# Modulated projection, causal convolution, state-space scan, leaky gate and GRU

A Trainium2 kernel in raw Bass, and a series of changes to it. Each change is traced through the code, then its result is given.

The kernel keeps one instruction stream per engine inside `nc.Block()` and orders them only with hand-placed semaphores. The sync engine loads `x`, the filters and all weights but `l0` and sends the output chunks; the PE transposes `x` in eight 512-column slabs, applies `l0`, then runs the Toeplitz convolution and the `ws`, `wp_b`, `wp_c` and `wo` projections over four windows of 32 time steps. The Scalar engine evaluates the activations, the Vector engine does the elementwise work and the state scan, and GpSimd builds constants and takes a share of the products. The eight PSUM banks are reused from phase to phase through the tables `BANK_U`, `BANK_B`, `BANK_C` and `BANK_Y`, so each new PE write must come after the last Scalar or Vector read of its bank. Six lead steps of the leaky layer run ahead of a paired chunk loop in which that layer, the GRU and the output projection advance together.

## The inputs

The reference program's inputs, by name, type and shape:

~~~text
x: float32 [32, 128, 128]
cond_1024: float32 [32, 128]
L0_cond_weight: float32 [128, 128]
L1_cond_conv_b: float32 [128]
L1_cond_Wp: float32 [128, 128]
L1_cond_bp: float32 [128]
L1_cond_Ws: float32 [128, 64]
L1_cond_bs: float32 [64]
L1_cond_A_log: float32 [64]
L1_cond_dt_log: float32 [64]
L1_cond_Wo: float32 [64, 128]
L1_cond_bo: float32 [128]
L2_cond_W: float32 [128, 256]
L2_cond_b: float32 [128]
L2_cond_alpha: float32 [128]
L3_cond_Wxz: float32 [128, 128]
L3_cond_bxz: float32 [128]
L3_cond_Whz: float32 [128, 128]
L3_cond_bhz: float32 [128]
L3_cond_Wxr: float32 [128, 128]
L3_cond_bxr: float32 [128]
L3_cond_Whr: float32 [128, 128]
L3_cond_bhr: float32 [128]
L3_cond_Wxh: float32 [128, 128]
L3_cond_bxh: float32 [128]
L3_cond_Whh: float32 [128, 128]
L3_cond_bhh: float32 [128]
L3_cond_Whq: float32 [128, 128]
L3_cond_bhq: float32 [128]
~~~

## The kernel

This version passes the check below. Parts that the changes do not touch are left out, as marked.

~~~python
import concourse.bass as bass
from concourse import mybir
from contextlib import ExitStack
BATCH = 32
TIME = 128
CH = 128
N_STATE = 64
COLS = TIME * BATCH
STEPS = 4
CHUNK = STEPS * BATCH
CHUNKS = TIME // STEPS
BANK = 512
SLABS = COLS // BANK
BLOCK = 32
WINDOWS = TIME // BLOCK
WCOLS = BLOCK * BATCH
GROUPS = CH // BLOCK
ROWLEN = 2 * BLOCK
HALF_B = BATCH // 2
HALF_T = TIME // 2
FIRST_WEIGHTS = 4
LEAD = 6
EPS = 1e-8
WEIGHTS = ["l0", "ws", "wp_b", "wp_c", "wo", "l2_h", "l2_z",
           "hr", "hz", "hh", "xr", "xz", "xh", "hq"]
VECTORS = ["conv_b", "bp_b", "bp_c", "bs", "bo", "a_log", "dt_log", "l2_b", "alpha",
           "bxr", "bhr", "bxz", "bhz", "bxh", "bhh"]
def build(nc, x, cond, weights, vectors, bhq, out):
    f32 = mybir.dt.float32
    ACT = mybir.ActivationFunctionType
    ALU = mybir.AluOpType
    ctx = ExitStack()
    with ctx:
        def sb(name, shape):
            return ctx.enter_context(nc.sbuf_tensor(name, shape, f32))
        def sem(name):
            return ctx.enter_context(nc.semaphore(name))
# ... lines 38 to 93 left out
        filt_dram = nc.dram_tensor("filt_dram", [(CH + 1) * ROWLEN], f32, kind="Internal")
        ps = ctx.enter_context(nc.psum_tensor("ps", [128, 8, BANK], f32))
# ... lines 96 to 100 left out
        SMALL = 7
        PROJ_B = 2
        BANK_U = [4, 5, 6, 7]
        BANK_B = [4, 5, 0, 1]
        BANK_C = [6, 7, 2, 3]
        BANK_Y = [(4, 5), (0, 1), (1, 3), (5, 7)]
        def w(name):
            return w_sb[:, WEIGHTS.index(name), :]
        def vec(name):
            k = VECTORS.index(name)
            return v_sb[:, k:k + 1]
        dt = soft[:, TIME * HALF_B + 1:TIME * HALF_B + 2]
        SOFT_AD = slice(TIME * HALF_B, TIME * HALF_B + 2)
        ZERO_DVE = 12
        XS_DVE = 4
        ADD_POOL = 2
        def wait_x1(engine, j):
            if j == 0:
                engine.wait_ge(x1_pool_done, ADD_POOL)
            else:
                engine.wait_ge(x1_done, 2 * (j + 1) - ADD_POOL)
        def win(j):
            return slice(j * BANK, (j + 1) * BANK)
        def bcast(t, n):
            return t[:, :].rearrange("p (o b) -> p o b", o=1).to_broadcast([CH, n, BATCH])
        def tb(t, lo, n):
            return t[:, lo:lo + n].rearrange("p (t b) -> p t b", b=BATCH)
        ld_cond, ld_w0, ld_w, ld_w_rest, ld_v, ld_bhq = (
            sem(n) for n in ("ld_cond", "ld_w0", "ld_w", "ld_w_rest", "ld_v", "ld_bhq"))
        ld_x = [sem("ld_x_first_half"), sem("ld_x_second_half")]
        st_filt, ld_toep = sem("st_filt"), sem("ld_toep")
        toep_zero_dve, toep_zero_pool = sem("toep_zero_dve"), sem("toep_zero_pool")
        const_ready = sem("const_ready")
        cond_turned = sem("cond_turned")
        filt_done = sem("filt_done")
        ys_done, sq_done = sem("ys_done"), sem("sq_done")
        norm_mm, norm_in, norm_root, norm_step = (
            sem(n) for n in ("norm_mm", "norm_in", "norm_root", "norm_step"))
        x_turned, xT_done, xs_done, xs_pool_done, l0_mm, l0_scaled, x1_done, x1_pool_done = (
            sem(n) for n in ("x_turned", "xT_done", "xs_done", "xs_pool_done", "l0_mm", "l0_scaled", "x1_done",
                             "x1_pool_done"))
        win_done, conv_mm, conv_copied, conv_done = (
            sem(n) for n in ("win_done", "conv_mm", "conv_copied", "conv_done"))
        pb_mm, pb_done = sem("pb_mm"), sem("pb_done")
        relu_done, abs_act_done, abs_dve_done, tanh_done, log_done, soft_done = (
            sem(n) for n in ("relu_done", "abs_act_done", "abs_dve_done", "tanh_done", "log_done", "soft_done"))
        decay_step, ad_relu, ad_abs, ad_tanh, ad_log = (
            sem(n) for n in ("decay_step", "ad_relu", "ad_abs", "ad_tanh", "ad_log"))
        u_mm, b_mm, c_mm, u_done = sem("u_mm"), sem("b_mm"), sem("c_mm"), sem("u_done")
        c_done = sem("c_done")
        carry_done = sem("carry_done")
        drive_done, scan_done, gated_done, y_mm, x2_done = (
            sem(n) for n in ("drive_done", "scan_done", "gated_done", "y_mm", "x2_done"))
        vec_done = sem("vec_done")
        pre_g, pre_sig, pre_gx, pre_s, pre_h = (
# ... lines 156 to 162 left out
                             "s_done"))
        x3_done, y_ready, y_done = sem("x3_done"), sem("y_ready"), sem("y_done")
        out_sent = [sem("out_sent_even"), sem("out_sent_odd")]
        out_v = out.rearrange("b (c s) d -> c s b d", s=STEPS)
        block = ctx.enter_context(nc.Block())
        @block.sync
        def _(sp_eng):
            sp_eng.dma_start(cond_nat[:, :], cond).then_inc(ld_cond, 16)
            x_v = x.rearrange("b (c s) d -> s b c d", s=STEPS)
            hc = CHUNKS // 2
            def load_x(half):
                for s in range(STEPS):
                    sp_eng.dma_start(x_nat[s * BATCH:(s + 1) * BATCH, half * hc:(half + 1) * hc, :],
                                     x_v[s, :, half * hc:(half + 1) * hc, :]).then_inc(ld_x[half], 16)
            load_x(0)
            sp_eng.wait_ge(filt_done, 2)
            sp_eng.dma_start(filt_dram[0:CH * ROWLEN].rearrange("(d m) -> d m", m=ROWLEN),
                             filt[:, :]).then_inc(st_filt, 16)
            sp_eng.dma_start(filt_dram[CH * ROWLEN:(CH + 1) * ROWLEN].rearrange("(o m) -> o m", o=1),
                             filt_end[:, :]).then_inc(st_filt, 16)
            load_x(1)
            sp_eng.dma_start(w_sb[:, 1:FIRST_WEIGHTS, :],
                             weights[:, 1:FIRST_WEIGHTS, :]).then_inc(ld_w, 16)
            sp_eng.wait_ge(st_filt, 32)
            sp_eng.wait_ge(toep_zero_dve, 1)
            sp_eng.wait_ge(toep_zero_pool, 1)
            for g in range(GROUPS):
                src = bass.AP(filt_dram, g * BLOCK * ROWLEN,
                              [[1, BLOCK], [ROWLEN, BLOCK], [BLOCK, 2], [1, BLOCK]])
                rows = slice(g * BLOCK, (g + 1) * BLOCK)
                sp_eng.dma_start(toep[rows, :, :, rows], src).then_inc(ld_toep, 16)
            sp_eng.dma_start(w_sb[:, FIRST_WEIGHTS:, :],
                             weights[:, FIRST_WEIGHTS:, :]).then_inc(ld_w_rest, 16)
            sp_eng.dma_start(bhq_rows[:, :], bhq.rearrange("(o n) -> o n", o=1)
                             .to_broadcast([128, CH])).then_inc(ld_bhq, 16)
            def send(pair, par, c):
                sp_eng.wait_ge(y_done, c + 1)
                sp_eng.dma_start(out_v[bass.ds(c, 1), :, :, :].rearrange("o s b d -> (o s) b d"),
                                 y_sb[:, par, :]).then_inc(out_sent[par], 16)
            with sp_eng.Fori(0, CHUNKS // 2) as pair:
                send(pair, 0, pair * 2)
                send(pair, 1, pair * 2 + 1)
            for par in range(2):
                sp_eng.wait_ge(out_sent[par], 16 * (CHUNKS // 2 + par))
        @block.gpsimd
        def _(pool):
            nc.gpsimd.memset(ident[:, :], 0.0).then_inc(const_ready, 1)
            nc.gpsimd.memset(flip[:, :], 0.0).then_inc(const_ready, 1)
            pool.wait_ge(const_ready, 2)
            nc.gpsimd.affine_select(out=ident[:, :], in_=ident[:, :], compare_op=ALU.not_equal,
                                    fill=1.0, base=0, pattern=[[-1, 128]],
                                    channel_multiplier=1).then_inc(const_ready, 1)
            nc.gpsimd.affine_select(out=flip[:, :], in_=flip[:, :], compare_op=ALU.not_equal,
                                    fill=1.0, base=1 - BATCH, pattern=[[1, BATCH]],
                                    channel_multiplier=1).then_inc(const_ready, 1)
            nc.gpsimd.memset(ones[:, :], 1.0).then_inc(const_ready, 1)
            nc.gpsimd.memset(filt[:, :], 0.0).then_inc(const_ready, 1)
            nc.gpsimd.memset(filt_end[:, :], 0.0).then_inc(const_ready, 1)
            nc.gpsimd.memset(half[:, :], 0.5).then_inc(const_ready, 1)
            nc.gpsimd.memset(decay_t[:, :, :], 1.0).then_inc(const_ready, 1)
            pool.wait_ge(const_ready, 9)
            nc.gpsimd.memset(decay_t[:, :, 0:1], 0.0).then_inc(const_ready, 1)
            nc.gpsimd.memset(toep[:, ZERO_DVE:, :, :], 0.0).then_inc(toep_zero_pool, 1)
            for q in range(ADD_POOL):
                cols = slice(q * BANK, (q + 1) * BANK)
                pool.wait_ge(l0_scaled, q + 1)
                nc.gpsimd.tensor_tensor(x1[:, cols], x1[:, cols], xT[:, cols],
                                        ALU.add).then_inc(x1_pool_done, 1)
            pool.wait_ge(ys_done, 2)
            for q in range(XS_DVE, SLABS):
                pool.wait_ge(xT_done, q + 1)
                nc.gpsimd.tensor_tensor(tb(xs, q * BANK, BANK), tb(xT, q * BANK, BANK),
                                        bcast(ysT, BANK // BATCH), ALU.mult).then_inc(xs_pool_done, 1)
        @block.scalar
        def _(act):
            act.dma_start(w_sb[:, 0, :], weights[:, 0, :]).then_inc(ld_w0, 16)
            act.dma_start(v_sb[:, :], vectors).then_inc(ld_v, 16)
            act.wait_ge(norm_in, 1)
            nc.scalar.activation(norm[:, 1, :], norm[:, 0, :], ACT.Sqrt).then_inc(norm_root, 1)
            k_log = VECTORS.index("a_log")
            log_pair = v_sb[:, k_log:k_log + 2]
            def decay_parts():
                nc.scalar.activation(soft[:, SOFT_AD], log_pair, ACT.Relu).then_inc(ad_relu, 1)
                nc.scalar.activation(log_in[:, SOFT_AD], log_pair, ACT.Abs).then_inc(ad_abs, 1)
                act.wait_ge(ad_abs, 1)
                nc.scalar.activation(log_in[:, SOFT_AD], log_in[:, SOFT_AD], ACT.Tanh,
                                     scale=0.5).then_inc(ad_tanh, 1)
                act.wait_ge(ad_tanh, 1)
                nc.scalar.activation(log_in[:, SOFT_AD], log_in[:, SOFT_AD], ACT.Ln,
                                     scale=0.5, bias=half[:, 0:1]).then_inc(ad_log, 1)
                nc.scalar.activation(warm[:, :], half[:, :], ACT.Tanh)
            def copy_u(j):
                act.wait_ge(u_mm, j + 1)
                nc.scalar.activation(u_sb[:, win(j)], ps[:, BANK_U[j], :], ACT.Identity,
                                     bias=vec("bs")).then_inc(u_done, 1)
            act.wait_ge(const_ready, 8)
            act.wait_ge(ld_v, 16)
            for q in range(SLABS):
                act.wait_ge(x_turned, q + 1)
                nc.scalar.activation(xT[:, q * BANK:(q + 1) * BANK], ps[:, q % 2, :],
                                     ACT.Copy).then_inc(xT_done, 1)
                if q == SLABS // 2 + 2:
                    copy_u(0)
# ... lines 266 to 268 left out
            def tanh_b(j):
                act.wait_ge(b_mm, j + 1)
                nc.scalar.activation(log_in[:, win(j)], ps[:, BANK_B[j], :], ACT.Tanh,
                                     bias=proj_b[:, 2:3], scale=0.5).then_inc(tanh_done, 1)
            def log_b(j):
                if j == 0:
                    act.wait_ge(abs_act_done, 1)
                else:
                    act.wait_ge(abs_dve_done, j)
                nc.scalar.activation(log_in[:, win(j)], log_in[:, win(j)], ACT.Ln,
                                     scale=0.5, bias=half[:, 0:1]).then_inc(log_done, 1)
            def tanh_c(j):
                act.wait_ge(c_mm, j + 1)
                nc.scalar.activation(gate_c[:, j * BLOCK:(j + 1) * BLOCK, :], ps[:, BANK_C[j], :]
                                     .rearrange("p (t b) -> p t b", b=HALF_B), ACT.Tanh,
                                     bias=proj_b[:, 1:2]).then_inc(c_done, 1)
            def lead_step(t):
                act.wait_ge(pre_g, t + 1)
                nc.scalar.activation(g_sb[:, :], ps_g[:, (t % STEPS) * BATCH:(t % STEPS + 1) * BATCH],
                                     ACT.Tanh, scale=0.5).then_inc(pre_sig, 1)
                act.wait_ge(pre_s, t + 1)
                nc.scalar.activation(h2[:, t // STEPS % 2, t % STEPS, :], s_sb[:, :],
                                     ACT.Tanh, scale=0.5).then_inc(pre_h, 1)
            for bank in range(SLABS):
                act.wait_ge(conv_mm, bank + 1)
                nc.scalar.activation(xs[:, bank * BANK:(bank + 1) * BANK], ps[:, bank, :],
                                     ACT.Copy).then_inc(conv_copied, 1)
            act.wait_ge(pb_done, 3)
            for j in range(WINDOWS):
                tanh_b(j)
                if j == 1:
                    act.wait_ge(tanh_done, 1)
                    nc.scalar.activation(log_in[:, win(0)], log_in[:, win(0)],
                                         ACT.Abs).then_inc(abs_act_done, 1)
            for j in range(WINDOWS):
                log_b(j)
            for j in range(WINDOWS):
                tanh_c(j)
            for t in range(LEAD):
                lead_step(t)
            def gates(n, k8, l2):
                par, k = k8 // STEPS, k8 % STEPS
                here = slice(k * BATCH, (k + 1) * BATCH)
                k2 = (k8 + LEAD) % STEPS
                act.wait_ge(r_ready, n)
                nc.scalar.activation(r_sb[:, :], ps_r[par][:, here], ACT.Tanh,
                                     scale=0.5).then_inc(r_sig, 1)
                act.wait_ge(z_ready, n)
                nc.scalar.activation(z_sb[:, :], ps_z[par][:, here], ACT.Tanh,
                                     scale=0.5).then_inc(z_sig, 1)
                if l2:
                    act.wait_ge(g_ready, n)
                    nc.scalar.activation(g_sb[:, :], ps_g[:, k2 * BATCH:(k2 + 1) * BATCH],
                                         ACT.Tanh, scale=0.5).then_inc(g_sig, 1)
            def candidate(n, k8, l2):
                par, k = k8 // STEPS, k8 % STEPS
                here = slice(k * BATCH, (k + 1) * BATCH)
                par2, k2 = (k8 + LEAD) // STEPS % 2, (k8 + LEAD) % STEPS
                act.wait_ge(c_ready, n)
                nc.scalar.activation(cand_sb[:, :], ps_c[par][:, here], ACT.Tanh).then_inc(c_tanh, 1)
                if l2:
                    act.wait_ge(s_done, n)
                    nc.scalar.activation(h2[:, par2, k2, :], s_sb[:, :], ACT.Tanh,
                                         scale=0.5).then_inc(h2_done, 1)
# ... lines 333 to 344 left out
        def _(dve):
# ... lines 346 to 376 left out
            def finish_x1(q):
                lo = q * BANK
                dve.wait_ge(l0_mm, q + 1)
                nc.vector.tensor_tensor(tb(x1, lo, BANK), ps[:, 2 + q % 2, :]
                                        .rearrange("p (t b) -> p t b", b=BATCH),
                                        bcast(dmod, slab_t), ALU.mult).then_inc(l0_scaled, 1)
                dve.wait_ge(l0_scaled, q + 1)
                if q >= ADD_POOL:
                    nc.vector.tensor_tensor(x1[:, lo:lo + BANK], x1[:, lo:lo + BANK],
                                            xT[:, lo:lo + BANK], ALU.add).then_inc(x1_done, 1)
            def window(j):
                wait_x1(dve, j)
                nc.vector.transpose(
                    x1_win[:, :, j, :].rearrange("p d b -> p b d"),
                    tb(x1, j * WCOLS, WCOLS)[:, ::-1, :].rearrange("p t b -> p b t")
                ).then_inc(win_done, 1)
            def scale_x(q):
                dve.wait_ge(xT_done, q + 1)
                nc.vector.tensor_tensor(tb(xs, q * BANK, BANK), tb(xT, q * BANK, BANK),
                                        bcast(ysT, slab_t), ALU.mult).then_inc(xs_done, 1)
            scale_x(0)
            for q in range(SLABS):
                if q + 1 < XS_DVE:
                    scale_x(q + 1)
                finish_x1(q)
                if q == 4:
                    window(0)
                if q == 6:
                    window(1)
            window(2)
            window(3)
            dve.wait_ge(ld_v, 16)
            dve.wait_ge(pb_mm, 2)
            nc.vector.tensor_tensor(proj_b[:, 0:1], ps[:, PROJ_B, 0:1], vec("bp_b"),
                                    ALU.add).then_inc(pb_done, 1)
            nc.vector.tensor_tensor(proj_b[:, 1:2], ps[:, PROJ_B, 1:2], vec("bp_c"),
                                    ALU.add).then_inc(pb_done, 1)
            dve.wait_ge(pb_done, 2)
            nc.vector.tensor_scalar(proj_b[:, 2:3], proj_b[:, 0:1], 0.5, None,
                                    ALU.mult).then_inc(pb_done, 1)
            dve.wait_ge(const_ready, 10)
            nc.vector.tensor_scalar(leak[:, :], vec("alpha"), -2.0, 2.0, ALU.mult,
                                    ALU.add).then_inc(vec_done, 1)
            for k, gate in enumerate(("r", "z", "h")):
                nc.vector.tensor_tensor(gbias[:, k:k + 1], vec("bx" + gate), vec("bh" + gate),
                                        ALU.add).then_inc(vec_done, 1)
            dve.wait_ge(vec_done, 4)
# ... lines 424 to 428 left out
            def turn_back(j):
                dve.wait_ge(conv_copied, SLABS)
                src = xs[:, :].rearrange("p (m j b) -> p j b m", j=WINDOWS, b=BATCH)
                nc.vector.transpose(tb(conv, j * WCOLS, WCOLS).rearrange("p t b -> p b t"),
                                    src[:, j, :, :]).then_inc(conv_done, 1)
            def abs_b(j):
                dve.wait_ge(tanh_done, j + 1)
                nc.vector.scalar_tensor_tensor(
                    out=log_in[:, win(j)], in0=log_in[:, win(j)], scalar=-1.0,
                    in1=log_in[:, win(j)], op0=ALU.mult, op1=ALU.max).then_inc(abs_dve_done, 1)
            def relu_b(j):
                dve.wait_ge(tanh_done, j + 1)
                nc.vector.tensor_scalar(soft[:, win(j)], ps[:, BANK_B[j], :], proj_b[:, 0:1], 0.0,
                                        ALU.add, ALU.max).then_inc(relu_done, 1)
            def half_cols(j):
                return slice(j % 2 * BLOCK, (j % 2 + 1) * BLOCK)
            def soft_window(j):
                dve.wait_ge(log_done, j + 1)
                dve.wait_ge(relu_done, j + 1)
                nc.vector.tensor_tensor(soft[:, win(j)], soft[:, win(j)], log_in[:, win(j)],
                                        ALU.subtract).then_inc(soft_done, 1)
            def drive_window(j):
                dve.wait_ge(soft_done, j + 2)
                dve.wait_ge(u_done, j + 1)
                nc.vector.tensor_tensor(
                    drive[:, j // 2, :, half_cols(j)].rearrange("p b t -> p t b"),
                    u_sb[:, win(j)].rearrange("p (t b) -> p t b", b=HALF_B),
                    soft[:, win(j)].rearrange("p (t b) -> p t b", b=HALF_B),
                    ALU.mult).then_inc(drive_done, 1)
            def scan(h):
                dve.wait_ge(drive_done, 2 * (h + 1))
                if h == 1:
                    nc.vector.scalar_tensor_tensor(
                        out=drive[:, 1, :, 0:1], in0=state[:, 0, :, HALF_T - 1:HALF_T],
                        scalar=dt_a[:, 1:2], in1=drive[:, 1, :, 0:1],
                        op0=ALU.mult, op1=ALU.add).then_inc(carry_done, 1)
                    dve.wait_ge(carry_done, 1)
                nc.vector.tensor_tensor_scan(state[:, h, :, :].rearrange("p b t -> p (b t)"),
                                             decay_t[:, :, :].rearrange("p b t -> p (b t)"),
                                             drive[:, h, :, :].rearrange("p b t -> p (b t)"),
                                             0.0, ALU.mult, ALU.add).then_inc(scan_done, 1)
            def gate_window(j):
                dve.wait_ge(c_done, j + 1)
                dve.wait_ge(scan_done, j // 2 + 1)
                nc.vector.scalar_tensor_tensor(
                    out=gated[:, j * BLOCK:(j + 1) * BLOCK, :],
                    in0=state[:, j // 2, :, half_cols(j)].rearrange("p b t -> p t b"),
                    scalar=dt, in1=gate_c[:, j * BLOCK:(j + 1) * BLOCK, :],
                    op0=ALU.mult, op1=ALU.mult).then_inc(gated_done, 1)
            def x2_window(j):
                dve.wait_ge(y_mm, j + 1)
                for hb in range(2):
                    cols = slice(hb * HALF_B, (hb + 1) * HALF_B)
                    nc.vector.scalar_tensor_tensor(
                        out=tb(x2, j * WCOLS, WCOLS)[:, :, cols],
                        in0=ps[:, BANK_Y[j][hb], :].rearrange("p (t b) -> p t b", b=HALF_B),
                        scalar=vec("bo"), in1=tb(x1, j * WCOLS, WCOLS)[:, :, cols],
                        op0=ALU.add, op1=ALU.add).then_inc(x2_done, 1)
            def lead_step(t):
                dve.wait_ge(pre_sig, t + 1)
                nc.vector.scalar_tensor_tensor(
                    out=gx_sb[:, :], in0=g_sb[:, :], scalar=1.0, in1=x2[:, t * BATCH:(t + 1) * BATCH],
                    op0=ALU.add, op1=ALU.mult).then_inc(pre_gx, 1)
                dve.wait_ge(pre_gx, t + 1)
                nc.vector.scalar_tensor_tensor(
                    out=s_sb[:, :], in0=h2[:, (t - 1) // STEPS % 2, (t - 1) % STEPS, :],
                    scalar=leak[:, :], in1=gx_sb[:, :], op0=ALU.mult, op1=ALU.add
                ).then_inc(pre_s, 1)
                if t % STEPS == STEPS - 1:
                    c = t // STEPS
                    dve.wait_ge(pre_h, t + 2)
                    nc.vector.tensor_tensor(x3[:, c % 2, :], x2[:, c * CHUNK:(c + 1) * CHUNK],
                                            h2[:, c % 2, :, :].rearrange("p s b -> p (s b)"),
                                            ALU.add).then_inc(x3_done, 1)
# ... lines 503 to 507 left out
            nc.vector.tensor_tensor(soft[:, SOFT_AD], soft[:, SOFT_AD], log_in[:, SOFT_AD],
                                    ALU.subtract).then_inc(soft_done, 1)
            dve.wait_ge(soft_done, 1)
            nc.vector.tensor_tensor(dt_a[:, 0:1], soft[:, SOFT_AD.start:SOFT_AD.start + 1], dt,
                                    ALU.mult).then_inc(decay_step, 1)
# ... lines 513 to 516 left out
            nc.vector.tensor_scalar(decay_t[:, :, :], decay_t[:, :, :], dt_a[:, 1:2], None,
                                    ALU.mult).then_inc(decay_step, 1)
            dve.wait_ge(pb_done, 3)
            dve.wait_ge(decay_step, 3)
            for j in range(WINDOWS):
                turn_back(j)
            abs_b(1)
            relu_b(0)
            relu_b(1)
            abs_b(2)
            abs_b(3)
            dve.wait_ge(ys_done, 2)
            nc.vector.tensor_copy(h2[:, 1, STEPS - 1, :], condT[:, :]).then_inc(pre_h, 1)
            nc.vector.tensor_copy(hid[:, 1, STEPS - 1, :], condT[:, :]).then_inc(hid_done, 1)
            soft_window(0)
            drive_window(0)
            soft_window(1)
            drive_window(1)
            scan(0)
# ... lines 536 to 544 left out
            dve.wait_ge(pre_h, 1)
            dve.wait_ge(x2_done, 2)
            lead_step(0)
            x2_window(1)
# ... lines 549 to 557 left out
            lead_step(5)
            dve.wait_ge(x2_done, 2 * WINDOWS)
            dve.wait_ge(ld_bhq, 16)
            nc.vector.memset(y_sb[:, 1, :], 0.0).then_inc(out_sent[1], 16)
            def send_y(c, par, sent):
                if not isinstance(sent, int) or sent > 0:
                    dve.wait_ge(out_sent[par], sent)
                dve.wait_ge(y_ready, c + 1)
                nc.vector.tensor_tensor(y_sb[:, par, :], ps_y, bhq_rows[:, :],
                                        ALU.add).then_inc(y_done, 1)
# ... lines 568 to 609 left out
            pairs = CHUNKS // 2
            def chunk_pair(pair, peeled, last):
                for k8 in range(2 * STEPS):
                    par = k8 // STEPS
                    out_chunk = pair * 2 + (par - 1)
                    out_count = None if peeled and par == 0 else pair * 16
                    step(pair * (2 * STEPS) + (k8 + 1), pair * (2 * CHUNK), k8,
                         not last or k8 < 2 * STEPS - LEAD, out_chunk, out_count)
# ... lines 618 to 623 left out
        def _(pe):
            def mm(o, lhsT, rhs, start=True, stop=True):
                return nc.tensor.matmul(o, lhsT, rhs, start=start, stop=stop, skip_group_check=True)
            def keep_streaming(o, times=1):
                for _ in range(times):
                    mm(o, ident[:, :], ones[:, 0:o.shape[-1]])
            FREE = 4
            pe.wait_ge(const_ready, 5)
            keep_streaming(ps[:, FREE, 0:CHUNK], 3)
            pe.wait_ge(ld_cond, 16)
            nc.tensor.transpose(ps[:, SMALL, 0:BATCH], cond_nat[:, :],
                                ident[0:BATCH, 0:BATCH]).then_inc(cond_turned, 1)
            nc.tensor.transpose(ps[:, SMALL, BATCH:2 * BATCH], cond_nat[:, :],
                                flip[:, :]).then_inc(cond_turned, 1)
            keep_streaming(ps[:, FREE, 0:CHUNK], 3)
            pe.wait_ge(ys_done, 2)
            pe.wait_ge(sq_done, 2)
            mm(ps[:, SMALL, 2 * BATCH:3 * BATCH], w0_sq[:, :], ys_sq[:, :]).then_inc(norm_mm, 1)
            keep_streaming(ps[:, FREE, 0:CHUNK], 5)
            per = BANK // CHUNK
            def turn_x(q):
                if q == 0:
                    pe.wait_ge(ld_x[0], 16 * STEPS)
                if q == SLABS // 2:
                    pe.wait_ge(ld_x[1], 16 * STEPS)
                if q >= 2:
                    pe.wait_ge(xT_done, q - 1)
                for i in range(per):
                    last = nc.tensor.transpose(ps[:, q % 2, i * CHUNK:(i + 1) * CHUNK],
                                               x_nat[:, q * per + i, :], ident[:, :])
                last.then_inc(x_turned, 1)
            def l0(q):
                if q < XS_DVE:
                    pe.wait_ge(xs_done, q + 1)
                else:
                    pe.wait_ge(xs_pool_done, q + 1 - XS_DVE)
                if q >= 2:
                    pe.wait_ge(l0_scaled, q - 1)
                mm(ps[:, 2 + q % 2, :], w("l0"), xs[:, q * BANK:(q + 1) * BANK]).then_inc(l0_mm, 1)
            def conv_channel(i):
                bank, at = i // per, i % per * CHUNK
                rhs = x1_win[:, i, :, :].rearrange("p j b -> p (j b)")
                mm(ps[:, bank, at:at + CHUNK], toep[:, i, 0, :], rhs, stop=False)
                return mm(ps[:, bank, at + BATCH:at + CHUNK], toep[:, i, 1, :],
                          rhs[:, 0:(WINDOWS - 1) * BATCH], start=False)
            def batch_halves(name, src, j, bank, done):
                for hb in range(2):
                    rhs = tb(src, j * WCOLS, WCOLS)[:, :, hb * HALF_B:(hb + 1) * HALF_B]
                    last = mm(ps[hb * N_STATE:(hb + 1) * N_STATE, bank, :],
                              w(name)[:, 0:N_STATE], rhs)
                last.then_inc(done, 1)
            def project_b(j):
                pe.wait_ge(conv_done, j + 1)
                batch_halves("wp_b", conv, j, BANK_B[j], b_mm)
            def project_c(j):
                batch_halves("wp_c", conv, j, BANK_C[j], c_mm)
            def project_y(j):
                pe.wait_ge(gated_done, j + 1)
                if j < 2:
                    pe.wait_ge(relu_done, 2 * (j + 1))
                elif j == 2:
                    pe.wait_ge(c_done, WINDOWS)
                    pe.wait_ge(x2_done, 4)
                for swap in range(2):
                    project_y_half(j, swap)
            def project_y_half(j, swap):
                for hb in range(2):
                    rows = slice(hb * N_STATE, (hb + 1) * N_STATE)
                    outs = slice((hb ^ swap) * N_STATE, ((hb ^ swap) + 1) * N_STATE)
                    last = mm(ps[outs, BANK_Y[j][hb], :], w("wo")[rows, outs],
                              gated[rows, j * BLOCK:(j + 1) * BLOCK, :]
                              .rearrange("p t b -> p (t b)"))
                if swap:
                    last.then_inc(y_mm, 1)
            turn_x(0)
            for q in range(SLABS):
                if q + 1 < SLABS:
                    turn_x(q + 1)
                if q % 2 == 0 and q >= 4:
                    j = q // 2 - 2
                    if j == 0:
                        pe.wait_ge(ld_w, 16)
                    wait_x1(pe, j)
                    batch_halves("ws", x1, j, BANK_U[j], u_mm)
                l0(q)
                if q < 4:
                    keep_streaming(ps[:, FREE, 0:CHUNK], 1)
            for j in (2, 3):
                wait_x1(pe, j)
                batch_halves("ws", x1, j, BANK_U[j], u_mm)
            pe.wait_ge(ld_v, 16)
            pe.wait_ge(l0_scaled, SLABS)
            for k, name in enumerate(("wp_b", "wp_c")):
                mm(ps[:, PROJ_B, k:k + 1], w(name), vec("conv_b")).then_inc(pb_mm, 1)
            keep_streaming(ps[:, 0, :], 2)
            pe.wait_ge(win_done, WINDOWS)
            pe.wait_ge(ld_toep, 16 * GROUPS)
            pe.wait_ge(u_done, WINDOWS)
            pe.wait_ge(pb_done, 2)
            for i in range(BLOCK):
                last = conv_channel(i)
                if i % per == per - 1:
                    last.then_inc(conv_mm, 1)
            pe.wait_ge(conv_copied, 1)
            keep_streaming(ps[:, 0, :], 2)
# ... lines 729 to 732 left out
            pe.wait_ge(ld_w_rest, 16)
            pe.wait_ge(relu_done, 1)
            keep_streaming(ps[:, BANK_B[0], :], 5)
            project_y(0)
            project_y(1)
            DIAG = {"r": 0, "z": 1, "h": 2, "g": 3}
            def bias(o, gate):
                return mm(o, dbias[:, DIAG[gate], :], ones[:, 0:CHUNK], stop=False)
            def project(o, name, rhs):
                return mm(o, w(name), rhs, start=False)
            def project_twice(o, name, rhs):
                return mm(o, halved[:, ("hr", "hh").index(name), :], rhs, start=False)
            def at_step(o, k):
                return o[:, k * BATCH:(k + 1) * BATCH]
            pe.wait_ge(vec_done, 10)
            pe.wait_ge(c_done, 2)
            pe.wait_ge(x2_done, 2)
            def lead_step(t):
                if t % STEPS == 0:
                    if t:
                        pe.wait_ge(pre_sig, t)
                    bias(ps_g, "g")
                    project(ps_g, "l2_z", x2[:, t * BATCH:t * BATCH + CHUNK])
                pe.wait_ge(pre_h, t + 1)
                project(at_step(ps_g, t % STEPS), "l2_h",
                        h2[:, (t - 1) // STEPS % 2, (t - 1) % STEPS, :]).then_inc(pre_g, 1)
            spare = ps[:, 7, :]
            lead_step(0)
            keep_streaming(spare, 1)
            lead_step(1)
            keep_streaming(spare, 1)
            lead_step(2)
            keep_streaming(spare, 1)
            lead_step(3)
            project_y(2)
            keep_streaming(spare, 1)
            lead_step(4)
            project_y(3)
            pe.wait_ge(x3_done, 1)
            pe.wait_ge(x2_done, 4)
            for gate, o in (("r", ps_r), ("z", ps_z), ("h", ps_c)):
                bias(o[0], gate)
                project(o[0], "x" + gate, x3[:, 0, :])
            lead_step(5)
            pe.wait_ge(hid_done, 1)
            h_init = hid[:, 1, STEPS - 1, :]
            project(at_step(ps_r[0], 0), "hr", h_init).then_inc(r_ready, 1)
            project(at_step(ps_z[0], 0), "hz", h_init).then_inc(z_ready, 1)
            pe.wait_ge(pre_h, LEAD + 1)
            project(at_step(ps_g, LEAD % STEPS), "l2_h",
                    h2[:, (LEAD - 1) // STEPS % 2, (LEAD - 1) % STEPS, :]).then_inc(g_ready, 1)
            pe.wait_ge(x2_done, 2 * WINDOWS)
            keep_streaming(ps[:, 1, :], 1)
            def fill(slot, pair, par, first, last_chunk, no_l2):
                nxt = 1 - par
                if slot == 1 and not first:
                    mm(ps_y, x3[:, nxt, :], ident[:, :], start=False).then_inc(y_ready, 1)
                elif slot > 9 or last_chunk or slot == 1 or (slot in (4, 5) and no_l2):
                    if slot > 9 and not last_chunk:
                        if not first:
                            pe.wait_ge(y_done, pair * 2 + par)
                        keep_streaming(ps_y)
                    else:
                        keep_streaming(ps_c[nxt])
                if last_chunk:
                    return
                if slot == 2:
                    bias(ps_r[nxt], "r")
                if slot == 3:
                    bias(ps_z[nxt], "z")
                if slot == 4 and not no_l2:
                    pe.wait_ge(g_sig, pair * (2 * STEPS) + (par * STEPS + 2))
                    bias(ps_g, "g")
                if slot == 5 and not no_l2:
                    lo = pair * (2 * CHUNK) + (par + 2) * CHUNK
                    project(ps_g, "l2_z", x2[:, bass.ds(lo, CHUNK)])
                if slot == 6:
                    bias(ps_c[nxt], "h")
                if slot == 7:
                    pe.wait_ge(x3_done, pair * 2 + (par + 2))
                    project(ps_r[nxt], "xr", x3[:, nxt, :])
                if slot == 8:
                    project(ps_z[nxt], "xz", x3[:, nxt, :])
                if slot == 9:
                    project(ps_c[nxt], "xh", x3[:, nxt, :])
            def step(pair, k8, peeled, last):
                par, k = k8 // STEPS, k8 % STEPS
                n = pair * (2 * STEPS) + (k8 + 1)
# ... lines 821 to 863 left out
def kernel(**inputs):
# ... lines 865 to 897 left out
    args = [nc.dram_tensor(k, a.shape, mybir.dt.from_np(a.dtype), kind="ExternalInput").ap()
            for k, a in arrays.items()]
    out = nc.dram_tensor("out", i["x"].shape, mybir.dt.float32, kind="ExternalOutput").ap()
# ... lines 901 to 904 left out
~~~

## The check

Each version is built for the chip and then run in the instruction-level simulator with its race detector on. The run must end, and the outputs must be finite and agree with the reference within bounds. A version can fail by a data race (a PSUM bank conflict among them), a semaphore race, a deadlock, NaN or inf, wrong values, a read of memory that it has not written, or a refusal by the build. The simulator fills memory that was never written with NaN and refuses most reads of bytes that still belong to an earlier tile.

## Change 1, to the kernel above

~~~diff
--- before.py
+++ after.py
@@ -523,7 +523,6 @@
             abs_b(1)
             relu_b(0)
             relu_b(1)
-            abs_b(2)
             abs_b(3)
             dve.wait_ge(ys_done, 2)
             nc.vector.tensor_copy(h2[:, 1, STEPS - 1, :], condT[:, :]).then_inc(pre_h, 1)
~~~

The change removes the call `abs_b(2)` from the Vector engine's sequence, leaving `abs_b(1)` and `abs_b(3)`. Two things are to be checked: whether window 2 of `log_in` holds absolute values before `log_b(2)` reads it, and whether `abs_dve_done` reaches every count that `log_b` waits for.

`tanh_b(2)` fills window 2 of `log_in` with tanh values of either sign. The removed `abs_b(2)` was the line that took their absolute value: Scalar's `ACT.Abs` covers `win(0)`, and the remaining calls cover windows 1 and 3. Window 2 keeps its signs.

`abs_dve_done` rises once per `abs_b` call, so `abs_b(1)` makes it 1 and `abs_b(3)` makes it 2. `log_b(2)` waits for 2. That count now comes from `abs_b(3)`, which touched another window, and the wait passes. `log_b(2)` then takes `ACT.Ln` of 0.5·t + 0.5. For t from 0 to 1 this argument stays between 0.5 and 1. For negative t it falls towards 0, and where the tanh has saturated to -1 in fp32 it is exactly 0, whose logarithm is minus infinity. Every such element leaves a nonfinite value in window 2 of `log_in`.

A second fault lies behind it: `log_b(3)` waits for 3 and only two increments exist. The Scalar engine runs `log_b(2)` ahead of `log_b(3)`, so the nonfinite result is met first.

Verdict: it produces NaN or inf.

Result: the version produced NaN or inf.

~~~text
NonfiniteError: dt.float32@log_in_set+1024:[[2050, 128], [1, 512]]_acted has 1642 nonfinite elements, 2.5054931640625%
~~~

## Change 2, to the kernel above

This one passes the check and is taken as given; some later changes start from it.

~~~diff
--- before.py
+++ after.py
@@ -19,6 +19,7 @@
 HALF_B = BATCH // 2
 HALF_T = TIME // 2
 FIRST_WEIGHTS = 4
+X_PARTS = [(0, 8), (8, 16), (16, CHUNKS)]
 LEAD = 6
 EPS = 1e-8
 WEIGHTS = ["l0", "ws", "wp_b", "wp_c", "wo", "l2_h", "l2_z",
@@ -127,7 +128,7 @@
             return t[:, lo:lo + n].rearrange("p (t b) -> p t b", b=BATCH)
         ld_cond, ld_w0, ld_w, ld_w_rest, ld_v, ld_bhq = (
             sem(n) for n in ("ld_cond", "ld_w0", "ld_w", "ld_w_rest", "ld_v", "ld_bhq"))
-        ld_x = [sem("ld_x_first_half"), sem("ld_x_second_half")]
+        ld_x = [sem("ld_x_%d" % part) for part in range(len(X_PARTS))]
         st_filt, ld_toep = sem("st_filt"), sem("ld_toep")
         toep_zero_dve, toep_zero_pool = sem("toep_zero_dve"), sem("toep_zero_pool")
         const_ready = sem("const_ready")
@@ -169,18 +170,19 @@
         def _(sp_eng):
             sp_eng.dma_start(cond_nat[:, :], cond).then_inc(ld_cond, 16)
             x_v = x.rearrange("b (c s) d -> s b c d", s=STEPS)
-            hc = CHUNKS // 2
-            def load_x(half):
+            def load_x(part):
+                first, after = X_PARTS[part]
                 for s in range(STEPS):
-                    sp_eng.dma_start(x_nat[s * BATCH:(s + 1) * BATCH, half * hc:(half + 1) * hc, :],
-                                     x_v[s, :, half * hc:(half + 1) * hc, :]).then_inc(ld_x[half], 16)
+                    sp_eng.dma_start(x_nat[s * BATCH:(s + 1) * BATCH, first:after, :],
+                                     x_v[s, :, first:after, :]).then_inc(ld_x[part], 16)
             load_x(0)
+            load_x(1)
             sp_eng.wait_ge(filt_done, 2)
             sp_eng.dma_start(filt_dram[0:CH * ROWLEN].rearrange("(d m) -> d m", m=ROWLEN),
                              filt[:, :]).then_inc(st_filt, 16)
             sp_eng.dma_start(filt_dram[CH * ROWLEN:(CH + 1) * ROWLEN].rearrange("(o m) -> o m", o=1),
                              filt_end[:, :]).then_inc(st_filt, 16)
-            load_x(1)
+            load_x(2)
             sp_eng.dma_start(w_sb[:, 1:FIRST_WEIGHTS, :],
                              weights[:, 1:FIRST_WEIGHTS, :]).then_inc(ld_w, 16)
             sp_eng.wait_ge(st_filt, 32)
@@ -404,13 +406,13 @@
                 if q == 6:
                     window(1)
             window(2)
-            window(3)
             dve.wait_ge(ld_v, 16)
             dve.wait_ge(pb_mm, 2)
             nc.vector.tensor_tensor(proj_b[:, 0:1], ps[:, PROJ_B, 0:1], vec("bp_b"),
                                     ALU.add).then_inc(pb_done, 1)
             nc.vector.tensor_tensor(proj_b[:, 1:2], ps[:, PROJ_B, 1:2], vec("bp_c"),
                                     ALU.add).then_inc(pb_done, 1)
+            window(3)
             dve.wait_ge(pb_done, 2)
             nc.vector.tensor_scalar(proj_b[:, 2:3], proj_b[:, 0:1], 0.5, None,
                                     ALU.mult).then_inc(pb_done, 1)
@@ -639,13 +641,12 @@
             pe.wait_ge(ys_done, 2)
             pe.wait_ge(sq_done, 2)
             mm(ps[:, SMALL, 2 * BATCH:3 * BATCH], w0_sq[:, :], ys_sq[:, :]).then_inc(norm_mm, 1)
-            keep_streaming(ps[:, FREE, 0:CHUNK], 5)
+            keep_streaming(ps[:, FREE, 0:CHUNK], 1)
             per = BANK // CHUNK
             def turn_x(q):
-                if q == 0:
-                    pe.wait_ge(ld_x[0], 16 * STEPS)
-                if q == SLABS // 2:
-                    pe.wait_ge(ld_x[1], 16 * STEPS)
+                for part, (first, after) in enumerate(X_PARTS):
+                    if q * per == first:
+                        pe.wait_ge(ld_x[part], 16 * STEPS)
                 if q >= 2:
                     pe.wait_ge(xT_done, q - 1)
                 for i in range(per):
@@ -708,14 +709,17 @@
                 l0(q)
                 if q < 4:
                     keep_streaming(ps[:, FREE, 0:CHUNK], 1)
-            for j in (2, 3):
+            for j in (2,):
                 wait_x1(pe, j)
                 batch_halves("ws", x1, j, BANK_U[j], u_mm)
             pe.wait_ge(ld_v, 16)
             pe.wait_ge(l0_scaled, SLABS)
             for k, name in enumerate(("wp_b", "wp_c")):
                 mm(ps[:, PROJ_B, k:k + 1], w(name), vec("conv_b")).then_inc(pb_mm, 1)
-            keep_streaming(ps[:, 0, :], 2)
+            for j in (3,):
+                wait_x1(pe, j)
+                batch_halves("ws", x1, j, BANK_U[j], u_mm)
+            keep_streaming(ps[:, 0, :], 1)
             pe.wait_ge(win_done, WINDOWS)
             pe.wait_ge(ld_toep, 16 * GROUPS)
             pe.wait_ge(u_done, WINDOWS)
@@ -747,33 +751,37 @@
             pe.wait_ge(vec_done, 10)
             pe.wait_ge(c_done, 2)
             pe.wait_ge(x2_done, 2)
+            def lead_chunk(t):
+                if t:
+                    pe.wait_ge(pre_sig, t)
+                bias(ps_g, "g")
+                project(ps_g, "l2_z", x2[:, t * BATCH:t * BATCH + CHUNK])
             def lead_step(t):
-                if t % STEPS == 0:
-                    if t:
-                        pe.wait_ge(pre_sig, t)
-                    bias(ps_g, "g")
-                    project(ps_g, "l2_z", x2[:, t * BATCH:t * BATCH + CHUNK])
                 pe.wait_ge(pre_h, t + 1)
                 project(at_step(ps_g, t % STEPS), "l2_h",
                         h2[:, (t - 1) // STEPS % 2, (t - 1) % STEPS, :]).then_inc(pre_g, 1)
             spare = ps[:, 7, :]
+            lead_chunk(0)
             lead_step(0)
             keep_streaming(spare, 1)
             lead_step(1)
+            pe.wait_ge(c_done, WINDOWS)
+            bias(ps_z[0], "z")
+            bias(ps_c[0], "h")
             keep_streaming(spare, 1)
             lead_step(2)
             keep_streaming(spare, 1)
+            pe.wait_ge(x2_done, 4)
+            bias(ps_r[0], "r")
             lead_step(3)
+            lead_chunk(STEPS)
             project_y(2)
-            keep_streaming(spare, 1)
             lead_step(4)
             project_y(3)
+            lead_step(5)
             pe.wait_ge(x3_done, 1)
-            pe.wait_ge(x2_done, 4)
             for gate, o in (("r", ps_r), ("z", ps_z), ("h", ps_c)):
-                bias(o[0], gate)
                 project(o[0], "x" + gate, x3[:, 0, :])
-            lead_step(5)
             pe.wait_ge(hid_done, 1)
             h_init = hid[:, 1, STEPS - 1, :]
             project(at_step(ps_r[0], 0), "hr", h_init).then_inc(r_ready, 1)
@@ -782,7 +790,7 @@
             project(at_step(ps_g, LEAD % STEPS), "l2_h",
                     h2[:, (LEAD - 1) // STEPS % 2, (LEAD - 1) % STEPS, :]).then_inc(g_ready, 1)
             pe.wait_ge(x2_done, 2 * WINDOWS)
-            keep_streaming(ps[:, 1, :], 1)
+            keep_streaming(ps[:, 1, :], 2)
             def fill(slot, pair, par, first, last_chunk, no_l2):
                 nxt = 1 - par
                 if slot == 1 and not first:
~~~

## Change 3, on top of change 2

~~~diff
--- before.py
+++ after.py
@@ -765,32 +765,30 @@
             lead_step(0)
             keep_streaming(spare, 1)
             lead_step(1)
-            pe.wait_ge(c_done, WINDOWS)
-            bias(ps_z[0], "z")
-            bias(ps_c[0], "h")
             keep_streaming(spare, 1)
             lead_step(2)
             keep_streaming(spare, 1)
+            lead_step(3)
+            keep_streaming(spare, 1)
+            lead_step(4)
+            project_y(2)
+            pe.wait_ge(x3_done, 1)
             pe.wait_ge(x2_done, 4)
-            bias(ps_r[0], "r")
-            lead_step(3)
-            lead_chunk(STEPS)
-            project_y(2)
-            lead_step(4)
-            project_y(3)
+            for gate, o in (("r", ps_r), ("z", ps_z), ("h", ps_c)):
+                bias(o[0], gate)
+                project(o[0], "x" + gate, x3[:, 0, :])
             lead_step(5)
-            pe.wait_ge(x3_done, 1)
-            for gate, o in (("r", ps_r), ("z", ps_z), ("h", ps_c)):
-                project(o[0], "x" + gate, x3[:, 0, :])
             pe.wait_ge(hid_done, 1)
             h_init = hid[:, 1, STEPS - 1, :]
             project(at_step(ps_r[0], 0), "hr", h_init).then_inc(r_ready, 1)
             project(at_step(ps_z[0], 0), "hz", h_init).then_inc(z_ready, 1)
+            project_y(3)
             pe.wait_ge(pre_h, LEAD + 1)
             project(at_step(ps_g, LEAD % STEPS), "l2_h",
                     h2[:, (LEAD - 1) // STEPS % 2, (LEAD - 1) % STEPS, :]).then_inc(g_ready, 1)
+            pe.wait_ge(x2_done, 6)
+            keep_streaming(ps[:, 1, :], 2)
             pe.wait_ge(x2_done, 2 * WINDOWS)
-            keep_streaming(ps[:, 1, :], 2)
             def fill(slot, pair, par, first, last_chunk, no_l2):
                 nxt = 1 - par
                 if slot == 1 and not first:
~~~

The change puts the gate biases back beside their `project` calls, moves `project_y(3)` behind the `z_ready` matmul, and drops the `lead_chunk(STEPS)` call. Two things are to be checked: whether `x2_window(3)` gets its `y_mm` count without a circular wait through `pre_h`, and whether `ps_g` holds the bias and `l2_z` product of the second chunk when `lead_step(4)` accumulates.

`x2_window(3)` waits for `y_mm` 4, the increment on the last matmul of `project_y(3)`. The PE now reaches that call after `lead_step(5)`, which waits for `pre_h` 6. The call stands ahead of `pe.wait_ge(pre_h, LEAD + 1)`, and `pre_h` 7 is the count that Vector's `lead_step(5)` feeds. The wait for 7 is therefore not in front of the matmuls that `x2_window(3)` needs, and no circle closes through it. The wait for 6 is fed by Vector's `lead_step(4)`; `x2_window(3)` stands behind that step, in lines left out, so that wait closes none either.

In the version it starts from, `lead_step` only adds the `l2_h` product with `start=False`. The starting bias and the `l2_z` product come from `lead_chunk`, and only `lead_chunk(0)` is left. `lead_step(4)` writes `at_step(ps_g, 0)`, which still holds the bias, the `l2_z` product of `x2` columns 0 to 31 and the `l2_h` product of step 0. The matmul adds to that sum. The product of columns 128 to 159 never enters.

`lead_step(5)` and the `g_ready` matmul do the same in the columns of steps 1 and 2. `pre_h` orders the accesses, so no race arises; the gates of the second chunk are wrong, and the outputs with them.

Verdict: it gives wrong values.

Result: the version gave wrong values.

~~~text
output 0 (32, 128, 128): relative error 4.639e-02 (under 2e-2 is asked for); farthest at (18, 7, 22): -5.295358657836914 for -3.5296897888183594
~~~

## Change 4, on top of change 2

This one passes the check and is taken as given; later changes start from it.

~~~diff
--- before.py
+++ after.py
@@ -138,13 +138,14 @@
         norm_mm, norm_in, norm_root, norm_step = (
             sem(n) for n in ("norm_mm", "norm_in", "norm_root", "norm_step"))
         x_turned, xT_done, xs_done, xs_pool_done, l0_mm, l0_scaled, x1_done, x1_pool_done = (
-            sem(n) for n in ("x_turned", "xT_done", "xs_done", "xs_pool_done", "l0_mm", "l0_scaled", "x1_done",
-                             "x1_pool_done"))
+            sem(n) for n in ("x_turned", "xT_done", "xs_done", "xs_pool_done", "l0_mm",
+                             "l0_scaled", "x1_done", "x1_pool_done"))
         win_done, conv_mm, conv_copied, conv_done = (
             sem(n) for n in ("win_done", "conv_mm", "conv_copied", "conv_done"))
         pb_mm, pb_done = sem("pb_mm"), sem("pb_done")
         relu_done, abs_act_done, abs_dve_done, tanh_done, log_done, soft_done = (
-            sem(n) for n in ("relu_done", "abs_act_done", "abs_dve_done", "tanh_done", "log_done", "soft_done"))
+            sem(n) for n in ("relu_done", "abs_act_done", "abs_dve_done", "tanh_done", "log_done",
+                             "soft_done"))
         decay_step, ad_relu, ad_abs, ad_tanh, ad_log = (
             sem(n) for n in ("decay_step", "ad_relu", "ad_abs", "ad_tanh", "ad_log"))
         u_mm, b_mm, c_mm, u_done = sem("u_mm"), sem("b_mm"), sem("c_mm"), sem("u_done")
@@ -197,13 +198,13 @@
                              weights[:, FIRST_WEIGHTS:, :]).then_inc(ld_w_rest, 16)
             sp_eng.dma_start(bhq_rows[:, :], bhq.rearrange("(o n) -> o n", o=1)
                              .to_broadcast([128, CH])).then_inc(ld_bhq, 16)
-            def send(pair, par, c):
+            def send(par, c):
                 sp_eng.wait_ge(y_done, c + 1)
                 sp_eng.dma_start(out_v[bass.ds(c, 1), :, :, :].rearrange("o s b d -> (o s) b d"),
                                  y_sb[:, par, :]).then_inc(out_sent[par], 16)
             with sp_eng.Fori(0, CHUNKS // 2) as pair:
-                send(pair, 0, pair * 2)
-                send(pair, 1, pair * 2 + 1)
+                send(0, pair * 2)
+                send(1, pair * 2 + 1)
             for par in range(2):
                 sp_eng.wait_ge(out_sent[par], 16 * (CHUNKS // 2 + par))
         @block.gpsimd
@@ -673,6 +674,9 @@
                     last = mm(ps[hb * N_STATE:(hb + 1) * N_STATE, bank, :],
                               w(name)[:, 0:N_STATE], rhs)
                 last.then_inc(done, 1)
+            def project_u(j):
+                wait_x1(pe, j)
+                batch_halves("ws", x1, j, BANK_U[j], u_mm)
             def project_b(j):
                 pe.wait_ge(conv_done, j + 1)
                 batch_halves("wp_b", conv, j, BANK_B[j], b_mm)
@@ -686,16 +690,13 @@
                     pe.wait_ge(c_done, WINDOWS)
                     pe.wait_ge(x2_done, 4)
                 for swap in range(2):
-                    project_y_half(j, swap)
-            def project_y_half(j, swap):
-                for hb in range(2):
-                    rows = slice(hb * N_STATE, (hb + 1) * N_STATE)
-                    outs = slice((hb ^ swap) * N_STATE, ((hb ^ swap) + 1) * N_STATE)
-                    last = mm(ps[outs, BANK_Y[j][hb], :], w("wo")[rows, outs],
-                              gated[rows, j * BLOCK:(j + 1) * BLOCK, :]
-                              .rearrange("p t b -> p (t b)"))
-                if swap:
-                    last.then_inc(y_mm, 1)
+                    for hb in range(2):
+                        rows = slice(hb * N_STATE, (hb + 1) * N_STATE)
+                        outs = slice((hb ^ swap) * N_STATE, ((hb ^ swap) + 1) * N_STATE)
+                        last = mm(ps[outs, BANK_Y[j][hb], :], w("wo")[rows, outs],
+                                  gated[rows, j * BLOCK:(j + 1) * BLOCK, :]
+                                  .rearrange("p t b -> p (t b)"))
+                last.then_inc(y_mm, 1)
             turn_x(0)
             for q in range(SLABS):
                 if q + 1 < SLABS:
@@ -709,16 +710,12 @@
                 l0(q)
                 if q < 4:
                     keep_streaming(ps[:, FREE, 0:CHUNK], 1)
-            for j in (2,):
-                wait_x1(pe, j)
-                batch_halves("ws", x1, j, BANK_U[j], u_mm)
+            project_u(2)
             pe.wait_ge(ld_v, 16)
             pe.wait_ge(l0_scaled, SLABS)
             for k, name in enumerate(("wp_b", "wp_c")):
                 mm(ps[:, PROJ_B, k:k + 1], w(name), vec("conv_b")).then_inc(pb_mm, 1)
-            for j in (3,):
-                wait_x1(pe, j)
-                batch_halves("ws", x1, j, BANK_U[j], u_mm)
+            project_u(3)
             keep_streaming(ps[:, 0, :], 1)
             pe.wait_ge(win_done, WINDOWS)
             pe.wait_ge(ld_toep, 16 * GROUPS)
~~~

## Change 5, on top of change 4

~~~diff
--- before.py
+++ after.py
@@ -710,13 +710,14 @@
                 l0(q)
                 if q < 4:
                     keep_streaming(ps[:, FREE, 0:CHUNK], 1)
-            project_u(2)
+            for j in (2, 3):
+                wait_x1(pe, j)
+                batch_halves("ws", x1, j, BANK_U[j], u_mm)
             pe.wait_ge(ld_v, 16)
             pe.wait_ge(l0_scaled, SLABS)
             for k, name in enumerate(("wp_b", "wp_c")):
                 mm(ps[:, PROJ_B, k:k + 1], w(name), vec("conv_b")).then_inc(pb_mm, 1)
-            project_u(3)
-            keep_streaming(ps[:, 0, :], 1)
+            keep_streaming(ps[:, 0, :], 2)
             pe.wait_ge(win_done, WINDOWS)
             pe.wait_ge(ld_toep, 16 * GROUPS)
             pe.wait_ge(u_done, WINDOWS)
~~~

The change issues the `ws` projections of windows 2 and 3 together before the `pb_mm` matmuls and runs two `keep_streaming` passes on bank 0 instead of one. Two things are to be checked: whether `wait_x1(pe, 3)` can be met before the Vector engine receives `pb_mm`, and whether bank 0 has no pending reader when `keep_streaming` writes it.

`wait_x1(pe, 3)` asks for `x1_done` 2·4 − 2 = 6. `finish_x1(q)` raises it for slabs 2 to 7, six times, in a Vector loop that stands before `window(2)` and before `dve.wait_ge(pb_mm, 2)`. The last of these needs `l0_mm` 8, which `l0(7)` raises inside the PE's own slab loop. Count 6 is reached with `pb_mm` still 0, so the PE passes on to the `pb_mm` matmuls and Vector is released. `finish_x1(7)` also waits for `l0_scaled` 8 before its add, so the projection into bank 7 still comes after all eight slabs were scaled. `win_done` 4 is asked for only later.

Bank 0 is read by Scalar's copies of slabs 0, 2, 4 and 6. `l0(7)` waited for `xs_pool_done` 4, and GpSimd's fourth product waits for `xT_done` 8, so all eight copies ended before `l0(7)`. Both streaming passes come later in the PE's stream. The next user of bank 0 is `conv_channel(0)`, whose first matmul starts afresh on the same engine; matmuls complete in program order, so the second pass leaves nothing behind.

Verdict: it passes the check.

Result: the version passed the check.
